# A change to a kernel

A Trainium2 kernel in raw Bass for eight cores. Each change is traced through the code before it is run; then its result is given, and at the end why.

## The inputs

From the reference program:

~~~python
kernel_name = 'mk_xattn_ffn_d4_seqx_r8_1b7636'
~~~

The reference program's inputs, by name, type and shape, before any split over the cores:

~~~text
x: float32 [8, 128, 128]
ctx_1024: float32 [8, 128, 128]
L0_xattn_in_proj_w: float32 [384, 128]
L0_xattn_in_proj_b: float32 [384]
L0_xattn_out_w: float32 [128, 128]
L0_xattn_out_b: float32 [128]
L0_ffn_ln_gamma: float32 [128]
L0_ffn_ln_beta: float32 [128]
L0_ffn_abel_w: float32 [128, 128]
L0_ffn_abel_b: float32 [128]
L0_ffn_moe_gate_w: float32 [128, 8]
L0_ffn_moe_gate_b: float32 [8]
L0_ffn_ew1: float32 [8, 128, 256]
L0_ffn_eb1: float32 [8, 256]
L0_ffn_ew2: float32 [8, 256, 128]
L0_ffn_eb2: float32 [8, 128]
L0_ffn_gens: float32 [3, 128, 128]
L0_ffn_gc_w: float32 [256, 1]
L0_ffn_gc_b: float32 [1]
L1_xattn_Wq: float32 [128, 128]
L1_xattn_bq: float32 [128]
L1_xattn_Wk: float32 [128, 128]
L1_xattn_bk: float32 [128]
L1_xattn_Wv: float32 [128, 128]
L1_xattn_bv: float32 [128]
L1_xattn_Wo: float32 [128, 128]
L1_xattn_bo: float32 [128]
L1_xattn_w1: float32 [64, 3]
L1_xattn_b1: float32 [64]
L1_xattn_w2: float32 [64, 64]
L1_xattn_b2: float32 [64]
L1_xattn_w3: float32 [1, 64]
L1_xattn_b3: float32 [1]
L1_ffn_w1: float32 [8, 512, 128]
L1_ffn_w2: float32 [8, 128, 256]
L1_ffn_router_w: float32 [8, 128]
L2_xattn_Wq: float32 [128, 128]
L2_xattn_Wk: float32 [128, 128]
L2_xattn_Wv: float32 [128, 128]
L2_xattn_Wo: float32 [128, 128]
L2_ffn_w_gate: float32 [512, 128]
L2_ffn_w_up: float32 [512, 128]
L2_ffn_w_down: float32 [128, 512]
L3_xattn_Wq: float32 [128, 512]
L3_xattn_Wkv: float32 [128, 1024]
L3_xattn_null_kv: float32 [2, 64]
L3_xattn_ln_q_g: float32 [512]
L3_xattn_ln_q_b: float32 [512]
L3_xattn_ln_out_g: float32 [512]
L3_xattn_ln_out_b: float32 [512]
L3_xattn_Wout: float32 [512, 128]
L3_ffn_gate_w: float32 [128, 8]
L3_ffn_gate_b: float32 [8]
L3_ffn_w1: float32 [8, 128, 512]
L3_ffn_b1: float32 [8, 512]
L3_ffn_w2: float32 [8, 512, 128]
L3_ffn_b2: float32 [8, 128]
~~~

## The kernel

This version passes the check below. Parts that the changes do not touch are left out, as marked.

~~~python
import concourse.bass as bass
from concourse import mybir
from contextlib import ExitStack
CORES = 8
T, D = 128, 128
NH, HD = 16, 8
GR, HG = 4, 4
E = 8
EPS = 1e-5
NEG = -1.0e30
LOG_T_MIN, LOG_T_MAX = -2.302585092994046, 2.302585092994046
LN2 = 0.6931471805599453
# ... lines 13 to 17 left out
ROOT = 177.0 ** 0.5
X3 = 2.0 / 3.0
X1, X2 = X3 * (1 + ROOT) / 88, X3 * (1 + ROOT) / 352
X4, X5 = (-271 + 29 * ROOT) / (315 * X3), 11 * (-1 + ROOT) / (1260 * X3)
X6, X7 = 11 * (-9 + ROOT) / (5040 * X3), (89 - ROOT) / (5040 * X3 ** 2)
Y2 = (857 - 58 * ROOT) / 630
CONST_COLS = dict(ident=128, iota8=8, mask4=4, ind16=16, causal_q=128, causal_k=128)
PARAM_COLS = dict(
    l0_wq=128, l0_wk=128, l0_wv=128, l0_bq=1, l0_bk=1, l0_bv=1,
# ... lines 27 to 32 left out
LOADS = [("l0_wq", "l0_bv"), ("l0_wo", "gc_b"), ("l1_wq", "l1_gate"), ("l2_wq", "null_v"), ("l2_wg", "l2_wd"),
# ... lines 34 to 43 left out
CONST_AT, CONST_N = places(CONST_COLS)
PARAM_AT, PARAM_N = places(PARAM_COLS)
ROW_AT, ROW_N = places(ROW_COLS)
def build(nc, x_in, ctx_in, gens_in, consts_in, params_in, rows_in, moe0_in, moe1_in, moe2_in, out):
# ... lines 48 to 52 left out
    with ctx:
# ... lines 54 to 58 left out
        ctxT = sb("ctxT", [D, T])
        consts = sb("consts", [128, CONST_N])
        params = sb("params", [128, PARAM_N])
        rows = sb("rows", [1, ROW_N])
        moe0 = sb("moe0", [128, E * sum(MOE_W[0])])
        moe1 = sb("moe1", [128, E * sum(MOE_W[1])])
        moe2 = sb("moe2", [128, E // 2 * sum(MOE_W[2])])
        assert E * sum(MOE_W[0]) == E // 2 * sum(MOE_W[2])
        def experts_of(tile, m):
            return tile[:].rearrange("p (e n) -> p e n", n=sum(MOE_W[m]))
# ... lines 69 to 73 left out
        gen, gen2, lift, mid, high, scaled, pw = [early[:, k].rearrange("p (a g n) -> p a g n", a=2, g=3) for k in range(7)]
        pws = [pw, lift]
        late = early[:].rearrange("p k n -> p (k n)")
        def const(name):
            at, n = CONST_AT[name]
            return consts[:, at:at + n]
        def par(name, lo=0, n=None):
            at, width = PARAM_AT[name]
            return params[:, at + lo:at + (width if n is None else lo + n)]
        def row(name, lo=0, n=None):
            at, width = ROW_AT[name]
            return rows[:, at + lo:at + (width if n is None else lo + n)]
# ... lines 86 to 98 left out
        kT = sb("kT", [D, 3, T])
        V = sb("V", [T, 3, D])
        Km = sb("Km", [D, HG * T])
# ... lines 102 to 105 left out
        def head_columns(half, first):
            at = half * 8 * 128 + first
# ... lines 108 to 167 left out
        o3T = blocks(Km[:])
# ... lines 169 to 175 left out
        bank = [ctx.enter_context(nc.psum_tensor(f"bank{i}", [128, 512], fp32)) for i in range(8)]
        xnT_at, q_at, oT_at, lg_at = slice(0, 128), slice(128, 256), slice(256, 384), slice(384, 384 + E)
        x_loaded, ctx_loaded, consts_loaded, masks_loaded, gens_loaded, rows_loaded, stored = [sem(n) for n in (
            "x_loaded", "ctx_loaded", "consts_loaded", "masks_loaded", "gens_loaded", "rows_loaded", "stored")]
        params_loaded = [sem(f"params_loaded{i}") for i in range(len(LOADS))]
# ... lines 181 to 186 left out
        kv_ps, k_ready, km_ready, v_ready = [sem(n) for n in ("kv_ps", "k_ready", "km_ready", "v_ready")]
# ... lines 188 to 193 left out
        gen_ps, gen2_ready, lift_ready, mid_ready, pw_ready, sq_ps, sq_ready = [sem(n) for n in (
            "gen_ps", "gen2_ready", "lift_ready", "mid_ready", "pw_ready", "sq_ps", "sq_ready")]
        turn_ready = sem("turn_ready")
        high_summed, low_summed = sem("high_summed"), sem("low_summed")
# ... lines 198 to 213 left out
        kT3_ps, kmax_ready, ekT_ready, ek_ps, ek_ready, v3_ps, v3_ready, ctx_ps, bd_ready, null_ready, null_made = [
            sem(n) for n in ("kT3_ps", "kmax_ready", "ekT_ready", "ek_ps", "ek_ready", "v3_ps", "v3_ready", "ctx_ps",
                             "bd_ready", "null_ready", "null_made")]
        lno_ps, lno_ready, q3_ps, qs_ready, qe_ready, qeT_ps, qeT_ready, o3_ps, o3_ready, o3T_ps, o3T_ready, y3_ps = [sem(n) for n in (
            "lno_ps", "lno_ready", "q3_ps", "qs_ready", "qe_ready", "qeT_ps", "qeT_ready", "o3_ps", "o3_ready", "o3T_ps", "o3T_ready", "y3_ps")]
        block = ctx.enter_context(nc.Block())
        HALVES = [slice(0, INNER // 2), slice(INNER // 2, INNER)]
        HEAD_HALVES = [slice(0, LH // 2), slice(LH // 2, LH)]
# ... lines 222 to 227 stand in the diff
        TURN = {0: 1, 1: 2, 2: 3, 3: 4, 4: 5, 6: 6, 7: 7}
        CHUNKS = [w2 // 128 for _, w2, _ in MOE_W]
        S_BANKS = [[0, 1, 2, 5], [0, 1, 2, 3], [0, 1, 2, 3]]
        UP_RING = [[0, 1], [0, 1, 5, 3], [0, 1, 2, 3]]
        DOWN_BANKS = [[2, 3, 2, 3, 2, 3, 2, 7], [6, 7, 2], [6, 7]]
        up_at = lambda m, e: bank[UP_RING[m][e % len(UP_RING[m])]]
        down_at = lambda m, e: bank[DOWN_BANKS[m][e % len(DOWN_BANKS[m])]][:, 0:D]
        AV_BANKS = [[2, 5], [5, 3], [1, 2]]
# ... lines 236 to 244 left out
        def _(sp):
            def load_params(n):
                first, last = LOADS[n]
                lo, hi = PARAM_AT[first][0], sum(PARAM_AT[last])
                sp.dma_start(params[:, lo:hi], params_in[:, lo:hi]).then_inc(params_loaded[n], 16)
            def load_experts(m):
                for i in range(E // EXPERTS_PER_LOAD):
                    e = slice(EXPERTS_PER_LOAD * i, EXPERTS_PER_LOAD * (i + 1))
                    place, to = experts_of([moe0, moe1, moe2][m], m), e
                    if m == 2 and i >= E // EXPERTS_PER_LOAD // 2:
                        sp.wait_ge(down_ps[0], E)
# ... lines 256 to 265 stand in the diff
            load_params(2)
            load_params(3)
            load_experts(0)
            sp.dma_start(consts[:, masks:CONST_N], consts_in[:, masks:CONST_N]).then_inc(masks_loaded, 16)
            load_experts(1)
            load_params(4)
            load_params(5)
            load_experts(2)
            sp.wait_ge(x_ready, 8)
            sp.dma_start(out, x[:]).then_inc(stored, 16)
            sp.wait_ge(stored, 16)
        @block.gpsimd
        def _(pool):
            steps = [0]
            def link(ins):
                steps[0] += 1
                ins.then_inc(pchain, 1)
                pool.wait_ge(pchain, steps[0])
# ... lines 284 to 294 left out
            for half in range(2):
                nc.gpsimd.memset(head_columns(half, 64 * (1 - half)), 1.0).then_inc(vz_made, 1)
            def value_columns(K):
                pool.wait_ge(v_ready, K + 1)
                if K:
                    pool.wait_ge(av_done, 2 * K)
                for half in range(2):
                    last = nc.gpsimd.tensor_copy(head_columns(half, 64 * half),
# ... lines 303 to 309 stand in the diff
                return nc.gpsimd.tensor_tensor(dst.rearrange("p (s t) -> p s t", s=HG), src.unsqueeze(1).broadcast_to([D, HG, T]),
                                               const("mask4").unsqueeze(2).broadcast_to([D, HG, T]), ALU.mult)
            def weight_quant(k):
                w = par(("l2_wg", "l2_wu", "l2_wd")[k])
                link(nc.gpsimd.tensor_scalar(wr[:, 0], w, wsc[:, 1, k:k + 1], MAGIC, ALU.mult, ALU.add))
                link(nc.gpsimd.tensor_scalar(wr[:, 1], wr[:, 0], MAGIC, 1.0, ALU.subtract, ALU.min))
                nc.gpsimd.tensor_scalar(wq[:, k, :], wr[:, 1], -1.0, None, ALU.max).then_inc(wq_ready, 1)
                pool.wait_ge(wq_ready, k + 1)
            pool.wait_ge(neghalf_made, 1)
            deviation(0)
            pool.wait_ge(consts_loaded, 16)
            pool.wait_ge(gens_loaded, 16)
            link(nc.gpsimd.tensor_scalar(flat(scaled), flat(gen), X5 / X4 * SCALED, 0.0, ALU.mult, ALU.add))
            link(nc.gpsimd.tensor_tensor(flat(high), flat(scaled), idt6, ALU.add))
# ... lines 324 to 332 stand in the diff
            pool.wait_ge(params_loaded[1], 16)
            nc.gpsimd.tensor_scalar(gammac[:], par("ln_gamma"), (1.0 + EPS) ** -0.5, None, ALU.mult).then_inc(gamma_made, 1)
            deviation(1)
            pool.wait_ge(mv_ready, 1)
            pool.wait_ge(x_ready, 1)
            link(nc.gpsimd.tensor_tensor(rstd[:, 8:9], veps[:, 8:9], neghalf[:], ALU.pow))
            link(nc.gpsimd.tensor_scalar(xres[:, 0], x[:], mv[:, 1, 0:1], rstd[:, 8:9], ALU.subtract, ALU.mult))
# ... lines 340 to 346 left out
            nc.gpsimd.tensor_copy(causq[:], const("causal_q"))
# ... lines 348 to 353 left out
            nc.gpsimd.tensor_tensor(nullpart, km[:, 3].unsqueeze(2).broadcast_to([128, BLOCKS, LD]),
                                    par("null_v").unsqueeze(1).broadcast_to([128, BLOCKS, LD]), ALU.mult).then_inc(null_made, 1)
# ... lines 356 to 365 left out
            pool.wait_ge(params_loaded[5], 16)
            nc.gpsimd.tensor_tensor(gwo, par("l3_wo").rearrange("p (j d) -> p j d", j=BLOCKS),
                                    par("lno_g").unsqueeze(2).broadcast_to([128, BLOCKS, D]), ALU.mult).then_inc(gwo_made, 1)
# ... lines 369 to 372 left out
        def _(act):
            copy = lambda dst, src: nc.scalar.activation(dst, src, ACT.Copy)
            def norm_turned(n):
                act.wait_ge(xnT_ps, TURN[n])
                src = bank[4][:, xnT_at]
                if n in (3, 7):
                    copy(rstd_row[:], src).then_inc(centred_ready, 1)
                else:
# ... lines 381 to 406 stand in the diff
                    copy(rstd_row[:], bank[RSTD_BANKS[2 * K]][:, 0:T]).then_inc(rstd_row_ready, 1)
                else:
                    act.wait_ge(q_ps, 1)
                if K == 1:
                    keys_values(2, 3)
                    act.wait_ge(q_scaled, 1)
                    nc.scalar.activation(qT[:, 0], qscaled[:], ACT.Identity, bias=par("l1_bq"),
                                         accum_out=qsum[:]).then_inc(q_ready, 1)
                    linear_keys()
                    for r in range(GR):
                        act.wait_ge(nms_ready, r + 1)
                        for h in range(HG * r, HG * (r + 1)):
                            if h == NH - 2:
                                last.then_inc(stat_half, 1)
                            last = nc.scalar.activation(Ein[:, T * h:T * (h + 1)],
                                                        bank[S_BANKS[1][r]][:, T * (h % HG):T * (h % HG + 1)],
                                                        ACT.Exp, scale=HG_SCALE, bias=nms[:, h:h + 1],
# ... lines 424 to 426 left out
                    for k in range(2):
                        act.wait_ge(mlp_ps, k + 1)
                        nc.scalar.activation(tmlp[:, k, :], bank[4][0:64, NH * k:NH * (k + 1)], ACT.Gelu,
                                             bias=par(f"t_b{k + 1}")[0:64]).then_inc(mlp_ready, 1)
# ... lines 431 to 434 left out
                    nc.scalar.activation(tinv[:], logt[:], ACT.Exp, scale=-1.0, bias=negln2[:]).then_inc(tinv_ready, 1)
                    act.wait_ge(tinv_ready, 1)
                    for h in range(HG):
                        nc.scalar.activation(Ex[:, T * h:T * (h + 1)], bank[ST_BANKS[1][0]][:, T * h:T * (h + 1)], ACT.Exp,
                                             scale=tinv[:, h:h + 1]).then_inc(head_exp_ready, 1)
                    for r in range(1, GR):
                        cols = slice(HG * T * r, HG * T * (r + 1))
                        act.wait_ge(ein_ready, r)
                        last = nc.scalar.activation(Ex[:, cols], Ein[:, cols], ACT.Exp)
# ... lines 444 to 450 stand in the diff
                            copy(gen2[:, a], bank[6 + a][:, 0:384].rearrange("p (g n) -> p g n", g=3)).then_inc(gen2_ready, 1)
                    for r in range(GR):
                        act.wait_ge(st_ps, GR * K + r + 1)
                        if K and r == 0:
                            act.wait_ge(av_done, 2 * K)
                        nc.scalar.activation(Ex[:, HG * T * r:HG * T * (r + 1)], bank[ST_BANKS[K][r]][:], ACT.Exp,
                                             scale=HG_SCALE).then_inc(exp_ready, 1)
# ... lines 458 to 462 left out
            def linear_keys():
                act.wait_ge(kmax_ready, 3)
                for j in range(BLOCKS):
                    nc.scalar.activation(EkT[:, j], bank[6][:, T * j:T * (j + 1)], ACT.Exp, bias=km[:, 1, j:j + 1],
                                         accum_out=km[:, 2, j:j + 1])
                nc.scalar.activation(km[:, 3], km[:, 0], ACT.Exp).then_inc(ekT_ready, 1)
            def experts(m):
                if m:
                    norm_turned([1, 3, 7][m])
                def router():
                    act.wait_ge(gap_ready, m + 1)
                    if m == 1:
                        nc.scalar.activation(pr[:], lg[:, 1], ACT.Exp, bias=sm[:, 1, 0:1],
# ... lines 476 to 482 left out
                for e in range(E):
# ... lines 484 to 494 left out
                    else:
                        bias_at = sum(MOE_W[m][:2])
                        for c in range(CHUNKS[m]):
                            last = nc.scalar.activation(hs[:, e % RING, 128 * c:128 * (c + 1)], src[:, 128 * c:128 * (c + 1)],
                                                        ACT.Gelu, bias=expert(m, e)[:, bias_at + c:bias_at + c + 1])
# ... lines 500 to 506 left out
                    if m == 1 and 2 <= e < 5:
                        act.wait_ge(params_loaded[4], 16)
                        nc.scalar.activation([qs, qe, o3][e - 2], par(("l2_wg", "l2_wu", "l2_wd")[e - 2]), ACT.Abs,
# ... lines 510 to 523 left out
            def linear_attention():
                norm_turned(6)
                act.wait_ge(lno_ps, 1)
                copy(lno, bank[6][:, 0:256].rearrange("p (k n) -> p k n", k=2)).then_inc(lno_ready, 1)
                for i, c in enumerate(HALVES):
                    act.wait_ge(qs_ready, i + 1)
                    nc.scalar.activation(qe[:, c], qs[:, c], ACT.Exp).then_inc(qe_ready, 1)
                for i, c in enumerate(HALVES):
                    act.wait_ge(qeT_ps, i + 1)
                    copy(qeT.rearrange("p j t -> p (j t)")[:, c], bank[QET_BANKS[i]][:, c]).then_inc(qeT_ready, 1)
                for i, c in enumerate(HALVES):
# ... lines 535 to 540 stand in the diff
            squared_half(0, 0)
            squared_half(0, 1).then_inc(sq_ready, 1)
            experts(0)
            act.wait_ge(v3_ps, 1)
            copy(V3, bank[7][:]).then_inc(v3_ready, 1)
            attention(1)
            experts(1)
            attention(2)
# ... lines 549 to 552 left out
        def _(dve):
            steps = [0]
            def link(ins):
                steps[0] += 1
                ins.then_inc(dchain, 1)
                dve.wait_ge(dchain, steps[0])
# ... lines 559 to 562 left out
            mask = const("mask4").unsqueeze(2).broadcast_to([128, HG, T])
            def layer_norm(n):
                src = out_of(n // 2) if n in (1, 3, 5) else x[:]
                link(nc.vector.bn_stats(bn[:], src))
                link(nc.vector.bn_aggr(mv[:, n], bn[:]))
                if n == 6:
                    nc.vector.tensor_scalar(xn[:, n], x[:], mv[:, n, 0:1], None, ALU.subtract).then_inc(xn_ready, 1)
                    link(nc.vector.tensor_scalar(ve3[:, 2:3], mv[:, n, 1:2], EPS, EPS, ALU.add, ALU.mult))
                    return
                shift = EPS ** 2 / (1.0 + EPS) if n == 1 else EPS
                nc.vector.tensor_scalar(veps[:, n:n + 1], mv[:, n, 1:2], shift, None, ALU.add).then_inc(veps_ready, 1)
# ... lines 574 to 580 stand in the diff
                        residual(1)
                    if n in (3, 7):
                        dve.wait_ge(rstd_ps, RSTD_ROWS[n])
                        dve.wait_ge(centred_ready, 1 if n == 3 else 2)
                        nc.vector.tensor_tensor(xnT[:, n], rstd_row[:], bank[RSTD_BANKS[n]][:, 0:T],
                                                ALU.mult).then_inc(xnT_ready, 1)
                    return
                dve.wait_ge(rstd_ready, n + 1 if n < 6 else n)
                nc.vector.tensor_scalar(xn[:, n], src, mv[:, n, 0:1], rstd[:, n:n + 1], ALU.subtract,
                                        ALU.mult).then_inc(xn_ready, 1)
            def series_fourth():
                dve.wait_ge(gens_loaded, 16)
                dve.wait_ge(gen2_ready, 2)
                nc.vector.scalar_tensor_tensor(flat(lift), flat(gen), X1 / (X2 * SCALED), flat(gen2), ALU.mult,
# ... lines 595 to 607 stand in the diff
                nc.vector.scalar_tensor_tensor(pw[:, a], bank[6 + a][:, 0:384].rearrange("p (g n) -> p g n", g=3), X4 * FOURTH,
                                               pw[:, a], ALU.mult, ALU.add).then_inc(pw_ready, 1)
            def squared(k, a=0):
                power = pws[(k + 1) % 2]
                if k < SQUARINGS - 1:
                    dve.wait_ge(sq_ps, 2 * k + a + 1)
                    last = nc.vector.tensor_copy(power[:, a], bank[6 + a][:, 0:384].rearrange("p (g n) -> p g n", g=3))
                    if a == 0:
# ... lines 616 to 622 left out
            def rotation_step(k):
                dve.wait_ge(sq_ps, 2 * SQUARINGS + k)
                nc.vector.tensor_copy([rot23, rot][k][:, 0:D], bank[6][:, 0:128]).then_inc(sq_ready, 1)
                if k == 1:
                    dve.wait_ge(sq_ready, SQUARINGS + 2)
                    nc.vector.scalar_tensor_tensor(gjunk[:, 1], rot[:, 0:D], 1.0, par("gc_m"), ALU.mult, ALU.mult,
                                                   accum_out=rot[:, D:D + 1]).then_inc(sq_ready, 1)
            def attention(K):
                layer_norm(2 * K)
                if K == 0:
                    dve.wait_ge(consts_loaded, 16)
# ... lines 634 to 650 left out
                else:
                    for r in range(GR):
                        dve.wait_ge(s_ps, GR * K + r + 1)
                        nc.vector.tensor_reduce(negmb[:, K, HG * r:HG * (r + 1)],
                                                bank[S_BANKS[K][r]][:].rearrange("p (s t) -> p s t", s=HG), AX.X, ALU.max,
                                                negate=True).then_inc(max_ready, 1)
                if K == 0:
                    series_fourth()
                for half in range(2):
                    dve.wait_ge(av_done, 2 * K + half + 1)
                    mine, other = slice(64 * half, 64 * half + 64), slice(64 - 64 * half, 128 - 64 * half)
                    link(nc.vector.reciprocal(rinv[mine], av_at(K, half)[other]))
                    last = nc.vector.tensor_tensor(oT[mine, K], av_at(K, half)[mine], rinv[mine], ALU.mult)
                    if K == 0 and half == 0:
# ... lines 665 to 671 stand in the diff
                nc.vector.tensor_copy(x[:], out_of(K)).then_inc(x_ready, 1)
            def link_x(ins):
                sums[0] += 1
                ins.then_inc(x_ready, 1)
                dve.wait_ge(x_ready, sums[0])
# ... lines 677 to 685 stand in the diff
                    for h in range(first, end):
                        e = Ein[:, T * h:T * (h + 1)]
                        last = nc.vector.scalar_tensor_tensor(Ex[:, T * h:T * (h + 1)], e, 1.0, e, ALU.mult, ALU.mult,
# ... lines 689 to 695 stand in the diff
                    link(nc.vector.tensor_reduce(negF[:, heads], scores.rearrange("p (s t) -> p s t", t=T), AX.X, ALU.max,
                                                 negate=True))
                    return nc.vector.tensor_scalar(nms[:, heads], negF[:, heads], HG_SCALE, None, ALU.mult)
                def maxima(r):
                    dve.wait_ge(s_ps, GR + r + 1)
                    maxima_of(slice(HG * r, HG * (r + 1)), bank[S_BANKS[1][r]][:]).then_inc(nms_ready, 1)
                maxima(0)
                maxima(1)
                maxima(2)
                squares(0, HG)
                maxima(3)
                squares(HG, 2 * HG)
                squares(2 * HG, 3 * HG)
                nc.vector.tensor_copy(negmb[:, 1], negF[:]).then_inc(max_ready, GR)
                nc.vector.tensor_scalar(F[:, 1], negF[:], -HG_SCALE / T, None, ALU.mult)
                squares(NH - HG, NH - 2)
# ... lines 712 to 727 left out
                for r in range(1, GR):
                    dve.wait_ge(st_ps, GR + r + 1)
                    nc.vector.tensor_tensor(Ein[:, HG * T * r:HG * T * (r + 1)].rearrange("p (s t) -> p s t", s=HG),
                                            bank[ST_BANKS[1][r]][:].rearrange("p (s t) -> p s t", s=HG),
                                            tinv[:, HG * r:HG * (r + 1)].unsqueeze(2).broadcast_to([128, HG, T]),
                                            ALU.mult).then_inc(ein_ready, 1)
                linear_context()
            def linear_key_maxima():
                dve.wait_ge(kT3_ps, 1)
                dve.wait_ge(params_loaded[3], 16)
                nc.vector.tensor_reduce(km[:, 0], bank[6][:].rearrange("p (j t) -> p j t", j=BLOCKS), AX.X,
                                        ALU.max).then_inc(kmax_ready, 1)
            def linear_key_shift():
                dve.wait_ge(kmax_ready, 1)
                link(nc.vector.tensor_tensor(km[:, 0], km[:, 0], par("null_k"), ALU.max))
                nc.vector.tensor_scalar(km[:, 1], km[:, 0], -1.0, None, ALU.mult).then_inc(kmax_ready, 1)
                dve.wait_ge(kmax_ready, 2)
                nc.vector.tensor_tensor(km[:, 0], par("null_k"), km[:, 1], ALU.add).then_inc(kmax_ready, 1)
# ... lines 746 to 750 left out
            def linear_context():
# ... lines 752 to 756 left out
                    last = nc.vector.tensor_tensor(Bs[rr], bank[6][rr].rearrange("p (j e) -> p j e", j=BLOCKS)[:, :, rr],
                                                   nullpart[rr], ALU.add)
                link(last)
                for s in range(2):
                    rr = slice(64 * s, 64 * s + 64)
                    last = nc.vector.tensor_tensor(Bd[rr, :, rr], Bs[rr],
                                                   km[rr, 4].unsqueeze(2).broadcast_to([64, BLOCKS, LD]), ALU.mult)
                last.then_inc(bd_ready, 1)
# ... lines 765 to 770 stand in the diff
                                            ALU.add).then_inc(xnT_ready, 1)
                gate_scores(m)
                lag = LAG[1]
                if m == 1:
                    for t in range(2):
                        gated_first(t)
                        gated(t)
                    top_softmax(1, lambda: gated_first(2), lambda: gated(2))
# ... lines 779 to 781 left out
                if m == 0:
                    dve.wait_ge(abel_ready, 1)
                    link(nc.vector.scalar_tensor_tensor(gjunk[:, 0], abel[:, 0], 1.0, par("gc_a"), ALU.mult, ALU.mult,
                                                        accum_out=gz[:, 0:1]))
                    nc.vector.tensor_scalar(gz[:, 1:2], gz[:, 0:1], par("gc_b"), 0.5, ALU.add, ALU.mult).then_inc(gz_ready, 1)
                for t in range(E + (lag if m == 1 else 0)):
# ... lines 788 to 792 left out
                    if e >= 0:
# ... lines 794 to 804 left out
                        elif e == 0 and m != 1:
                            nc.vector.tensor_scalar(into, down_at(m, e), w, None, ALU.mult).then_inc(acc_done[m], 1)
                        elif e < (LATE if m == 0 else E) - 1:
                            nc.vector.scalar_tensor_tensor(into, down_at(m, e), w, x[:] if e == 0 else before, ALU.mult,
                                                           ALU.add).then_inc(acc_done[m], 1)
                        elif m == 0:
# ... lines 811 to 817 left out
                    elif m == 0 and e < 2 * SQUARINGS - 3:
# ... lines 819 to 848 left out
            def gate_scores(m):
# ... lines 850 to 855 left out
                else:
                    link(nc.vector.tensor_tensor(lg[:, m], src, par("l0_gate_b" if m == 0 else "l3_gate_b"), ALU.add))
                    link(nc.vector.max(mx[:, m], lg[:, m]))
                    nc.vector.tensor_tensor(s[:, 0:1], mx[:, m, 1:2], mx[:, m, 0:1], ALU.subtract).then_inc(gap_ready, 1)
            def top_softmax(m, first, second):
# ... lines 861 to 863 left out
                first()
# ... lines 865 to 869 left out
            def gate_weights(m, first=None, second=None):
                s = sm[:, m]
                found = signal(nc.vector.max_index(ix[:, m], mx[:, m], lg[:, m]))
                if first:
                    first()
# ... lines 875 to 932 left out
            def linear_attention():
                layer_norm(6)
                dve.wait_ge(params_loaded[5], 16)
# ... lines 936 to 942 left out
                for i, c in enumerate(HALVES):
                    last = nc.vector.scalar_tensor_tensor(qg[:, 0, c], bank[i][:, c], mv3[:, 0, 0:1], par("lnq_g")[:, c],
# ... lines 945 to 947 left out
                normed = [signal(nc.vector.scalar_tensor_tensor(qg[:, 1, c], qg[:, 0, c], rs3[:, 0:1], par("lnq_b")[:, c], ALU.mult,
# ... lines 949 to 953 left out
                for i, h in enumerate(HEAD_HALVES):
                    dve.wait_ge(dchain, topped[i])
                    nc.vector.tensor_tensor(heads(qs)[:, h], heads(qg[:, 1])[:, h],
                                            qh[:, 0, h].unsqueeze(2).broadcast_to([T, LH // 2, LD]),
# ... lines 958 to 961 left out
                for i, h in enumerate(HEAD_HALVES):
                    dve.wait_ge(o3_ps, i + 1)
                    nc.vector.tensor_tensor(heads(o3)[:, h], heads(bank[O3_BANKS[i]][:])[:, h],
                                            qh[:, 2, h].unsqueeze(2).broadcast_to([T, LH // 2, LD]), ALU.mult).then_inc(o3_ready, 1)
# ... lines 966 to 978 left out
            dve.wait_ge(params_loaded[1], 16)
# ... lines 980 to 987 left out
        def _(pe):
            mm = nc.tensor.matmul
            def keys_values(K, ps):
                wk, wv = par(f"l{K}_wk"), par(f"l{K}_wv")
                if K == 0:
                    pe.wait_ge(ctx_loaded, 16)
                    pe.wait_ge(params_loaded[0], 16)
                mm(bank[ps][:, 0:128], wk, ctxT[:], start=True, stop=True)
                mm(bank[ps][:, 128:256], ctxT[:], wv, start=True, stop=True).then_inc(kv_ps, 1)
            def turn_norm(n):
                pe.wait_ge(xn_ready, n + 1)
                nc.tensor.transpose(bank[4][:, xnT_at], xn[:, n], ident).then_inc(xnT_ps, 1)
            def scale_row(n):
                pe.wait_ge(rstd_ready, n + 1 if n < 6 else n)
                mm(bank[RSTD_BANKS[n]][:, 0:T], rstd[:, n:n + 1].broadcast_to([T, D]), ident, start=True,
                   stop=True).then_inc(rstd_ps, 1)
            def attention(K):
# ... lines 1005 to 1010 stand in the diff
                    scale_row(2 * K)
                pe.wait_ge(xnT_ready, TURN[2 * K])
                mm(bank[4][:, q_at], par(f"l{K}_wq"), xnT[:, 2 * K], start=True, stop=True).then_inc(q_ps, 1)
                if K == 1:
                    keep_clock(4, 5)
                if K == 0:
                    pe.wait_ge(gens_loaded, 16)
                    product_half(gen, gen, 6, 0).then_inc(gen_ps, 1)
# ... lines 1019 to 1021 left out
                def scores(r):
                    rr = slice(32 * r, 32 * r + 32)
                    dst = bank[S_BANKS[K][r]]
                    mm(dst[:], qT[rr, K // 2], Km[rr], start=K < 2, stop=True).then_inc(s_ps, 1)
                def scores_turned(*groups):
                    for s in range(HG):
                        cols = slice(T * s, T * (s + 1))
                        for r in groups:
                            rr = slice(32 * r, 32 * r + 32)
                            mm(bank[ST_BANKS[K][r]][:, cols], Km[rr, cols], qT[rr, K // 2], start=K < 2 and s == 0,
                               stop=True, skip_group_check=True)
                def less_maxima(r):
                    pe.wait_ge(max_ready, g + r + 1)
                    dst = bank[ST_BANKS[K][r]]
                    for s in range(HG):
                        h = HG * r + s
                        last = mm(dst[:, T * s:T * (s + 1)], negmb[:, K, h:h + 1].broadcast_to([T, T]), identb[:],
                                  start=False, stop=True, skip_group_check=True)
                    last.then_inc(st_ps, 1)
                def values(r):
# ... lines 1042 to 1045 left out
                    for h in range(HG * r, HG * (r + 1)):
# ... lines 1047 to 1054 left out
                pe.wait_ge(km_ready, K + 1)
                if K == 1:
# ... lines 1057 to 1068 left out
                    keep_clock(2, 5)
                    pe.wait_ge(feat_ready, 1)
                    for a in range(3):
                        last = mm(bank[4][0:64, 0:NH], par("t_w1", 64 * a, 64), F[:, a], start=a == 0, stop=a == 2)
                    last.then_inc(mlp_ps, 1)
                    pe.wait_ge(mlp_ready, 1)
                    mm(bank[4][0:64, NH:2 * NH], par("t_w2")[0:64], tmlp[:, 0], start=True, stop=True).then_inc(mlp_ps, 1)
                    keep_clock(1, 5)
                    mm(bank[5][:, 0:NH], ones[0:1], par("t_b3")[0:1].broadcast_to([1, NH]), start=True, stop=False)
                    pe.wait_ge(mlp_ready, 2)
                    mm(bank[5][:, 0:NH], par("t_w3")[0:64], tmlp[:, 1], start=False, stop=True).then_inc(mlp_ps, 1)
# ... lines 1080 to 1085 left out
                    keep_clock(2, 3)
                    for r in range(GR):
                        values(r)
                elif K == 0:
# ... lines 1090 to 1094 left out
                    for k in range(3):
                        last = nc.tensor.transpose(bank[7][:, 128 * k:128 * (k + 1)], gen2[:, 0, k, :], ident)
                    last.then_inc(gen_ps, 1)
# ... lines 1098 to 1106 left out
                    product(gen2, lift, 6).then_inc(gen_ps, 1)
# ... lines 1108 to 1120 left out
                    values(2)
                    values(3)
                if K < 2:
                    pe.wait_ge(rows_loaded, 16)
                    pe.wait_ge(params_loaded[1], 16)
                    mm(out_of(K), par(f"l{K}_bv").broadcast_to([D, T]), par(f"l{K}_wo"), start=True, stop=False)
                    mm(out_of(K), ones[0:1, 0:T], row(f"l{K}_bo"), start=False, stop=False)
                pe.wait_ge(x_loaded, 16) if K == 0 else pe.wait_ge(x_ready, 2 * K)
# ... lines 1129 to 1138 stand in the diff
                mm(bank[ST_BANKS[2][r]][:], identb[:], causk[:].unsqueeze(1).broadcast_to([128, HG, T]), start=True, stop=True)
            def keep_clock(n, ps=7):
                for _ in range(n):
                    mm(bank[ps][:, 0:128], ones[:], ones[:], start=True, stop=True)
            def linear_keys():
                pe.wait_ge(params_loaded[3], 16)
                for j in range(BLOCKS):
                    last = mm(bank[6][:, T * j:T * (j + 1)], par("l3_wk", 128 * j, 128), ctxT[:], start=True, stop=True)
                last.then_inc(kT3_ps, 1)
            def linear_values():
                pe.wait_ge(params_loaded[3], 16)
                mm(bank[7][:], ctxT[:], par("l3_wv"), start=True, stop=True).then_inc(v3_ps, 1)
            def product_half(left, right, ps, a):
                for k in range(3):
                    last = mm(bank[ps + a][:, 128 * k:128 * k + 128], left[:, 1 - a, k, :], right[:, a, k, :], start=True,
                              stop=True)
                return last
            def product(left, right, ps):
                product_half(left, right, ps, 0)
                return product_half(left, right, ps, 1)
            def squaring(k, halves=(0,)):
                power = pws[k % 2]
                if k:
                    pe.wait_ge(sq_ready, k)
                else:
                    pe.wait_ge(pw_ready, 2)
                if k < SQUARINGS - 1:
                    for a in halves:
                        product_half(power, power, 6, a).then_inc(sq_ps, 1)
                else:
                    for a, i in ((1, 0), (1, 1), (0, 2)):
                        last = mm(bank[6 + a][:, 128 * i:128 * i + 128], power[:, 1 - a, i, :], power[:, a, i, :], start=True,
                                  stop=True)
                    last.then_inc(sq_ps, 1)
# ... lines 1173 to 1177 left out
            def rotation_step(k):
                pe.wait_ge(sq_ready, SQUARINGS + k)
                mm(bank[6][:, 0:128], pw[:, 1, 1 - k, :], pw[:, 0, 2, :] if k == 0 else rot23[:], start=True,
                   stop=True).then_inc(sq_ps, 1)
            def experts(m):
                n = [1, 3, 7][m]
                turn_norm(n)
                if m:
# ... lines 1186 to 1192 stand in the diff
                    mm(bank[4][:, lg_at], xnT[:, n], par(["l0_gate", "l1_gate", "l3_gate"][m]), start=True,
                       stop=True).then_inc(lg_ps, 1)
                if m == 0:
# ... lines 1196 to 1201 stand in the diff
                        pe.wait_ge(moe_loaded[m][e // EXPERTS_PER_LOAD], 16)
                    if e >= ring:
                        pe.wait_ge(h_ready[m], e - ring + 1)
                    for c in range(w1 // 128):
                        cols = slice(128 * c, 128 * (c + 1))
                        last = mm(up_at(m, e)[:, cols], expert(m, e)[:, cols], xnT[:, n], start=True, stop=True)
                    last.then_inc(up_ps[m], 1)
                def down(e):
# ... lines 1210 to 1222 left out
                def router_turned():
                    pe.wait_ge(wgt_ready, m + 1)
                    if m == 0:
                        pe.wait_ge(abel_ready, 1)
                        for i in range(2):
                            mm(bank[4][:, T * i:T * (i + 1)], wgt[:, 0, LATE + i:LATE + i + 1].broadcast_to([T, D]), ident,
                               start=True, stop=True)
                    nc.tensor.transpose(bank[4][0:E, oT_at], wgt[:, m], ident).then_inc(wT_ps, 1)
                def second_biases():
                    pe.wait_ge(wT_ready, 1 if m == 0 else 2)
                    mm(bank[5][:, 0:D], wT[:], par("l0_b2" if m == 0 else "l3_b2")[0:E], start=True, stop=True).then_inc(bias_ps, 1)
                lag = LAG[m]
                for t in range(E + lag):
# ... lines 1236 to 1245 left out
                    if m == 0 and t < 2 * SQUARINGS - 3:
                        (turned if t % 2 else squaring)((t + 2) // 2 if t % 2 == 0 else (t + 1) // 2)
                    elif m == 0 and t < 2 * SQUARINGS - 1:
# ... lines 1249 to 1261 left out
            def bit_ffn():
                pe.wait_ge(xq_ready, 1)
                nc.tensor.transpose(bank[4][:].bitcast(bf16)[:, 0:T], xq[:], identb[:]).then_inc(xqT_ps, 1)
                keep_clock(1)
# ... lines 1266 to 1269 left out
                keep_clock(14)
# ... lines 1271 to 1275 left out
                keep_clock(2)
# ... lines 1277 to 1282 left out
            def linear_attention():
                turn_norm(6)
                keep_clock(2)
                pe.wait_ge(params_loaded[5], 16)
                pe.wait_ge(xnT_ready, TURN[6])
                for i, c in enumerate(HALVES):
                    mm(bank[i][:, c], xnT[:, 6], par("l3_wq")[:, c], start=True, stop=True).then_inc(q3_ps, 1)
                pe.wait_ge(gwo_made, 1)
                for j in range(BLOCKS):
                    mm(bank[6][:, 0:128], par("lno_b", j, 1).broadcast_to([128, T]), par("l3_wo", 128 * j, 128),
# ... lines 1293 to 1296 left out
                keep_clock(9)
# ... lines 1298 to 1303 left out
                keep_clock(1)
# ... lines 1305 to 1310 left out
                keep_clock(1)
                for j in range(BLOCKS):
                    cols = slice(128 * j, 128 * (j + 1))
                    pe.wait_ge(o3_ready, j // 2 + 1)
                    turned = nc.tensor.transpose(bank[O3T_BANKS[j // 2]][:, cols], o3[:, cols], ident)
                    if j % 2:
                        turned.then_inc(o3T_ps, 1)
                keep_clock(1)
                for j in range(BLOCKS):
                    pe.wait_ge(o3T_ready, j // 2 + 1)
# ... lines 1321 to 1332 stand in the diff
            keys_values(2, 3)
            attention(1)
            keep_clock(5)
            experts(1)
            pe.wait_ge(caus_made, 1)
            for r in (0, 1, 3):
                causal(r)
# ... lines 1340 to 1345 left out
            keep_clock(10)
            bit_ffn()
            keep_clock(6)
            linear_attention()
            keep_clock(7)
            experts(2)
def kernel(**inputs):
# ... lines 1353 to 1361 left out
    def wide(v, k=128):
        return np.broadcast_to(np.reshape(v, (1, -1)), (k, v.size))
# ... lines 1364 to 1372 left out
    p["l0_bq"], p["l0_bk"], p["l0_bv"] = col(b[0:D]), col(b[D:2 * D]), col(b[2 * D:])
# ... lines 1374 to 1383 left out
    p["t_w3"] = pad(np.broadcast_to(g["L1_xattn_w3"].T, (64, 128)))
# ... lines 1385 to 1395 left out
    params = np.concatenate([p[name] for name in PARAM_COLS], axis=1)
# ... lines 1397 to 1400 left out
    c = dict(ident=np.eye(128), iota8=np.broadcast_to(np.arange(8), (128, 8)),
             mask4=(part[:, None] // HD % HG == np.arange(HG)), ind16=(part[:, None] // HD == np.arange(NH)),
             causal_q=np.where(part[None, :] > part[:, None], NEG, 0.0),
             causal_k=np.where(part[:, None] > part[None, :], NEG, 0.0))
    consts = np.concatenate([c[name].astype(np.float32) for name in CONST_COLS], axis=1)
    def first(w1):
# ... lines 1407 to 1413 left out
    shared = dict(
        gens_in=np.stack([gens, gens.transpose(0, 2, 1)]).transpose(2, 0, 1, 3),
        consts_in=consts, params_in=params, rows_in=rows,
        moe0_in=np.concatenate([first(g["L0_ffn_ew1"]), second(g["L0_ffn_ew2"]), first_bias(g["L0_ffn_eb1"])], axis=2),
        moe1_in=np.concatenate([first(g["L1_ffn_w1"].transpose(0, 2, 1)), second(g["L1_ffn_w2"].transpose(0, 2, 1))], axis=2),
        moe2_in=np.concatenate([first(g["L3_ffn_w1"]), second(g["L3_ffn_w2"]), first_bias(g["L3_ffn_b1"])], axis=2))
    shared = {k: np.ascontiguousarray(a) for k, a in shared.items()}
    in_maps = [dict(x_in=np.ascontiguousarray(g["x"][i]), ctx_in=np.ascontiguousarray(g["ctx_1024"][i].T), **shared)
# ... lines 1422 to 1428 left out
~~~

## The check

Each version is built for the chip and then run in the instruction-level simulator with its race detector on. The run must end, and the outputs must be finite and agree with the reference within bounds. A version can fail by a data race, a semaphore race, a deadlock, NaN or inf, wrong values, a read of memory that it has not written, or a refusal by the build. The simulator fills memory that was never written with NaN and refuses most reads of bytes that still belong to an earlier tile.

## Change 1, to the kernel above

~~~diff
--- before.py
+++ after.py
@@ -222,6 +222,7 @@
         QET_BANKS, O3_BANKS, O3T_BANKS = [1, 0], [2, 4], [3, 1]
         SCALED = 2.0 ** -SQUARINGS
         FOURTH = X2 * SCALED ** 4
+        masks = CONST_AT["causal_q"][0]
         idt6 = ident.unsqueeze(1).broadcast_to([128, 6, 128])
         def flat(a):
             return a.rearrange("p a g n -> p (a g) n")
@@ -256,10 +257,6 @@
                         place, to = experts_of(moe0, 2), slice(e.start - E // 2, e.stop - E // 2)
                     sp.dma_start(place[:, to, :], moe_in[m][:, e, :]).then_inc(moe_loaded[m][i], 16)
             sp.dma_start(x[:], x_in).then_inc(x_loaded, 16)
-            masks = CONST_AT["causal_q"][0]
-            sp.dma_start(ctxT[:], ctx_in).then_inc(ctx_loaded, 16)
-            load_params(0)
-            sp.dma_start(consts[:, 0:masks], consts_in[:, 0:masks]).then_inc(consts_loaded, 16)
             sp.dma_start(gen, gens_in).then_inc(gens_loaded, 16)
             sp.dma_start(rows[:], rows_in).then_inc(rows_loaded, 16)
             load_params(1)
@@ -303,7 +300,7 @@
                                                  V[:, K, 64 * half:64 * half + 64].rearrange("p (h d) -> p h d", d=HD))
                 last.then_inc(vz_ready, 1)
             def head_keys(K):
-                pool.wait_ge(k_ready, K + 1)
+                pool.wait_ge(k_ready, K)
                 pool.wait_ge(st_ps, GR * K)
                 in_group(Km[:], kT[:, K]).then_inc(km_ready, 1)
             def in_group(dst, src):
@@ -324,9 +321,9 @@
             value_columns(0)
             pool.wait_ge(gen2_ready, 2)
             link(nc.gpsimd.tensor_scalar(flat(scaled), flat(gen2), X6 / X4 * SCALED ** 2, 0.0, ALU.mult, ALU.add))
-            link(nc.gpsimd.tensor_tensor(flat(high), flat(scaled), flat(high), ALU.add))
-            nc.gpsimd.tensor_scalar(flat(scaled), flat(gen), SCALED, 0.0, ALU.mult, ALU.add).then_inc(high_summed, 1)
+            nc.gpsimd.tensor_tensor(flat(high), flat(scaled), flat(high), ALU.add).then_inc(high_summed, 1)
             pool.wait_ge(high_summed, 1)
+            link(nc.gpsimd.tensor_scalar(flat(scaled), flat(gen), SCALED, 0.0, ALU.mult, ALU.add))
             link(nc.gpsimd.tensor_tensor(flat(pw), flat(scaled), idt6, ALU.add))
             link(nc.gpsimd.tensor_scalar(flat(scaled), flat(gen2), Y2 * SCALED ** 2, 0.0, ALU.mult, ALU.add))
             nc.gpsimd.tensor_tensor(flat(pw), flat(scaled), flat(pw), ALU.add).then_inc(low_summed, 1)
@@ -381,26 +378,19 @@
                     copy(xnT[:, n], src).then_inc(xnT_ready, 1)
             def keys_values(K, ps):
                 act.wait_ge(kv_ps, K + 1)
-                if K == 0:
-                    act.wait_ge(params_loaded[0], 16)
                 if K == 1:
                     act.wait_ge(params_loaded[2], 16)
                 if K == 2:
                     copy(kT[:, K], bank[ps][:, 0:128]).then_inc(k_ready, 1)
-                elif K == 1:
+                else:
                     nc.scalar.activation(kT[:, K], bank[ps][:, 0:128], ACT.Identity, bias=par(f"l{K}_bk"),
                                          accum_out=ksum[:]).then_inc(k_ready, 1)
-                else:
-                    nc.scalar.activation(kT[:, K], bank[ps][:, 0:128], ACT.Identity, bias=par(f"l{K}_bk")).then_inc(k_ready, 1)
-                if K:
-                    values_copied(K, ps)
+                values_copied(K, ps)
             def values_copied(K, ps):
                 copy(V[:, K], bank[ps][:, 128:256]).then_inc(v_ready, 1)
             def attention(K):
                 if K != 1:
                     norm_turned(2 * K)
-                if K == 0:
-                    keys_values(0, 3)
                 src = bank[4][:, q_at]
                 if K:
                     act.wait_ge(rstd_ps, RSTD_ROWS[2 * K])
@@ -444,7 +434,9 @@
                         last.then_inc(exp_ready, 2 if r == 1 else 1)
                 else:
                     if K == 0:
+                        act.wait_ge(params_loaded[0], 16)
                         nc.scalar.activation(qT[:, 0], src, ACT.Identity, bias=par("l0_bq")).then_inc(q_ready, 1)
+                        act.wait_ge(km_ready, 1)
                         values_copied(0, 3)
                         for a in range(2):
                             act.wait_ge(gen_ps, a + 1)
@@ -535,6 +527,11 @@
                     act.wait_ge(o3T_ps, i + 1)
                     copy(o3T.rearrange("p j t -> p (j t)")[:, c], bank[O3T_BANKS[i]][:, c]).then_inc(o3T_ready, 1)
                 act.preload_act_table(ACT.Gelu)
+            first, last = LOADS[0]
+            lo, hi = PARAM_AT[first][0], sum(PARAM_AT[last])
+            act.dma_start(consts[:, 0:masks], consts_in[:, 0:masks]).then_inc(consts_loaded, 16)
+            act.dma_start(ctxT[:], ctx_in).then_inc(ctx_loaded, 16)
+            act.dma_start(params[:, lo:hi], params_in[:, lo:hi]).then_inc(params_loaded[0], 16)
             act.preload_act_table(ACT.Exp)
             attention(0)
             keys_values(1, 2)
@@ -574,7 +571,7 @@
                 if n == 1:
                     nc.vector.tensor_scalar(veps[:, 8:9], mv[:, 1, 1:2], EPS, None, ALU.add).then_inc(mv_ready, 1)
                     residual(0)
-                    series_sum(1)
+                    series_sum(0)
                 if n in (2, 3, 4, 5, 7):
                     nc.vector.tensor_scalar(xn[:, n], src, mv[:, n, 0:1], None, ALU.subtract).then_inc(xn_ready, 1)
                     if n == 3:
@@ -595,13 +592,17 @@
                                                ALU.add).then_inc(lift_ready, 1)
             def halves(ps):
                 return [(a, bank[ps + a][:, 0:384].rearrange("p (g n) -> p g n", g=3)) for a in range(2)]
+            def series_mid(a):
+                return nc.vector.scalar_tensor_tensor(mid[:, a], gen2[:, a], X3 * SCALED ** 2 / FOURTH, halves(6)[a][1], ALU.mult,
+                                                      ALU.add)
+            def series_high(a):
+                return nc.vector.scalar_tensor_tensor(high[:, a], halves(6)[a][1], X7 / X4 * FOURTH, high[:, a], ALU.mult, ALU.add)
             def series_eighth():
                 dve.wait_ge(gen_ps, 3)
                 dve.wait_ge(high_summed, 1)
-                for a, fourth in halves(6):
-                    nc.vector.scalar_tensor_tensor(mid[:, a], gen2[:, a], X3 * SCALED ** 2 / FOURTH, fourth, ALU.mult, ALU.add)
-                    last = nc.vector.scalar_tensor_tensor(high[:, a], fourth, X7 / X4 * FOURTH, high[:, a], ALU.mult, ALU.add)
-                last.then_inc(mid_ready, 1)
+                series_mid(1)
+                series_high(0)
+                series_mid(0).then_inc(mid_ready, 1)
             def series_sum(a):
                 dve.wait_ge(gen_ps, 4 + a)
                 dve.wait_ge(low_summed, 1)
@@ -665,7 +666,7 @@
                         series_eighth()
                 last.then_inc(oT_ready, 1)
                 if K == 0:
-                    series_sum(0)
+                    series_high(1).then_inc(mid_ready, 1)
                 dve.wait_ge(out_ps, K + 1)
             def residual(K):
                 sums[0] += 1
@@ -677,9 +678,10 @@
             sums = [0]
             def masked_keys():
                 dve.wait_ge(params_loaded[0], 16)
-                dve.wait_ge(k_ready, 1)
-                nc.vector.tensor_tensor(Km[:].rearrange("p (s t) -> p s t", s=HG), kT[:, 0].unsqueeze(1).broadcast_to([D, HG, T]),
-                                        mask, ALU.mult).then_inc(km_ready, 1)
+                dve.wait_ge(kv_ps, 1)
+                nc.vector.scalar_tensor_tensor(Km[:].rearrange("p (s t) -> p s t", s=HG),
+                                               bank[3][:, 0:128].unsqueeze(1).broadcast_to([D, HG, T]), par("l0_bk"), mask,
+                                               ALU.add, ALU.mult).then_inc(km_ready, 1)
             def statistics():
                 def squares(first, end):
                     dve.wait_ge(stat_half, 1) if end == NH - 2 else dve.wait_ge(stat_ready, (end - 1) // HG + 1)
@@ -689,7 +691,7 @@
                                                               accum_out=zsum[:, 1, h:h + 1])
                     return last
                 dve.wait_ge(q_ready, 2)
-                dve.wait_ge(k_ready, 2)
+                dve.wait_ge(k_ready, 1)
                 link(nc.vector.tensor_scalar(F[:, 0], const("ind16"), qsum[:], ksum[:], ALU.mult, ALU.mult))
                 nc.vector.tensor_scalar(F[:, 0], F[:, 0], HG_SCALE / (T * T), None, ALU.mult)
                 def maxima_of(heads, scores):
@@ -765,6 +767,7 @@
             def experts(m):
                 layer_norm([1, 3, 7][m])
                 if m == 0:
+                    series_sum(1)
                     dve.wait_ge(xnT_ps, TURN[1])
                     dve.wait_ge(gamma_made, 1)
                     nc.vector.tensor_scalar(xnT[:, 1], bank[4][:, xnT_at], gammac[:], par("ln_beta"), ALU.mult,
@@ -1005,6 +1008,7 @@
                 g = GR * K
                 turn_norm(2 * K)
                 if K == 0:
+                    keep_clock(3)
                     keys_values(0, 3)
                 else:
                     keep_clock(1, 5)
@@ -1129,10 +1133,12 @@
                 mm(out_of(K), ident, x[:], start=K == 2, stop=False)
                 if K == 0:
                     pe.wait_ge(mid_ready, 1)
-                    for a in range(2):
-                        product_half(mid, high, 6, a).then_inc(gen_ps, 1)
+                    product_half(mid, high, 6, 0).then_inc(gen_ps, 1)
                 pe.wait_ge(oT_ready, K + 1)
                 mm(out_of(K), oT[:, K], par(f"l{K}_wo"), start=False, stop=True).then_inc(out_ps, 1)
+                if K == 0:
+                    pe.wait_ge(mid_ready, 2)
+                    product_half(mid, high, 6, 1).then_inc(gen_ps, 1)
             def causal(r):
                 mm(bank[S_BANKS[2][r]][:], identb[:], causq[:].unsqueeze(1).broadcast_to([128, HG, T]), start=True, stop=False)
             def causal_turned(r):
@@ -1186,7 +1192,7 @@
                     scale_row(n)
                     keep_clock(1)
                 else:
-                    squaring(0, (1,))
+                    squaring(0)
                 pe.wait_ge(xnT_ready, TURN[n])
                 w1 = MOE_W[m][0]
                 def router():
@@ -1196,6 +1202,7 @@
                     router()
                     mm(bank[5][:, 0:128], ones[0:1, 0:T], row("abel_b"), start=True, stop=False)
                     mm(bank[5][:, 0:128], xnT[:, n], par("abel_w"), start=False, stop=True).then_inc(abel_ps, 1)
+                    squaring(0, (1,))
                 def up(e):
                     ring = len(UP_RING[m])
                     if e % EXPERTS_PER_LOAD == 0:
@@ -1321,12 +1328,11 @@
                     last = mm(bank[5][:, 0:128], o3T[:, j], gwo[:, j], start=j == 0, stop=j == BLOCKS - 1)
                 last.then_inc(y3_ps, 1)
             pe.wait_ge(ones_made, 1)
-            keep_clock(17)
+            keep_clock(10)
             pe.wait_ge(consts_loaded, 16)
             attention(0)
             pe.wait_ge(params_loaded[2], 16)
             keys_values(1, 2)
-            squaring(0)
             experts(0)
             linear_keys()
             linear_values()
~~~

### Trace

1. Inventory, in diff order.
 - `masks` moves to build scope. Three SP loads (ctxT, params group 0, consts below the masks) leave SP.
 - Pool: `head_keys` waits `k_ready` K instead of K+1. `high_summed` moves to the second write of `high`, before `scaled` is rewritten.
 - ACT: `keys_values(0, 3)` goes, with its k_ready increment. The `params_loaded[0]` wait moves before qT, and a `km_ready` 1 wait goes before `values_copied(0, 3)`. ACT issues the three loads.
 - DVE: `series_sum(0)` moves into `layer_norm(1)` and `series_sum(1)` into `experts(0)`. `series_eighth` is split, with `series_high(1)` after oT raising `mid_ready` to 2. `masked_keys` reads bank 3 directly. `statistics` waits k_ready 1.
 - PE: `keep_clock(3)` on bank 7, product half 1 after the output matmul, `squaring(0)` in `experts(0)` with half 1 after abel, and 10 warm-up matmuls instead of 17.

2. Loads. Do all readers wait on semaphores that are still raised?
 - `act.dma_start(...)` adds 16 to each of `consts_loaded`, `ctx_loaded` and `params_loaded[0]`, once each.
 - PE waits consts before `attention(0)`, and ctx and params in `keys_values(0, 3)`. DVE waits consts in `attention` and params in `masked_keys`. Pool waits consts. ACT waits params before `bias=par("l0_bq")`.
 - The Trainium skill on DMA says ACT and SP queues both generate descriptors in hardware, and that only the full 16 means the data has landed. Each load has its own semaphore and each wait asks for 16.
 - The slices `0:masks` and `masks:CONST_N` are disjoint. `first`, `last`, `lo`, `hi` are names at the ACT function's level, and the printed nested functions assign their own `last`. Closed.

3. k_ready count. Formerly 1, 2, 3 for K=0, 1, 2; now K=1 gives 1 and K=2 gives 2.
 - `head_keys(1)` waits 1 and `head_keys(2)` waits 2, each the increment that follows its kT write. `statistics` needs ksum from K=1 and waits 1.
 - `accum_out=ksum[:]` now stands in the `else`, which only K=1 reaches, since the K=0 call is gone.
 - Any wait on k_ready in left-out lines cannot be judged. The printed ones agree.

4. The new masked keys. `scalar_tensor_tensor(Km, bank[3][:, 0:128] broadcast, l0_bk, mask, add, mult)`.
 - Shapes are [128,4,128] on all sides. One tensor is in PSUM and one in SBUF, and the scalar is [128,1]. The one-PSUM-input limit in the Trainium skill's PSUM page is met.
 - The value is (k + bk)·mask, the same as before.
 - `dve.wait_ge(kv_ps, 1)` follows both writes to bank 3, because the increment sits on the second matmul and matmuls finish in order.
 - Does ACT read bank 3 at the same time? ACT waits `km_ready` 1 before the V copy. Could Pool supply that 1? `head_keys(1)` needs k_ready 1, which ACT raises only in `keys_values(1, 2)`, after this wait. So only DVE can.
 - That wait also carries kv_ps to ACT, which no longer waits on it directly.
 - A later PE write to bank 3 ordered by v_ready also follows the DVE read, since v_ready comes after km_ready on ACT.

5. Does this start-up chain hang? DVE makes xn[0] in `layer_norm(0)`. PE transposes, runs `keep_clock(3)`, then keys_values. ACT copies xnT, PE makes q, ACT makes qT, then waits km_ready. DVE raises km_ready with no need of ACT beyond the loads, which ACT issues before any wait. The chain ends. Bank 7 receives its first product later in PE order, so the warm-up there destroys nothing.

6. Pool `scaled` and `high`. The add into `high` reads `scaled` and raises high_summed, Pool waits 1, then rewrites `scaled` under `link`, and `pw` reads it after. DVE waits high_summed 1, which still covers the final `high`. Closed.

7. The split series. gen_ps is 3 after `product(gen2, lift, 6)`: 1 for half 0, 2 for the transposes that ACT copies from bank 7, 3 for the product.
 - `product_half(mid, high, 6, 0)` uses mid[:,1] and high[:,0] and writes bank 6.
 - Before `mid_ready` 1, DVE runs `series_mid(1)` from bank 7, `series_high(0)` from bank 6 and `series_mid(0)` from bank 6. Both operands exist and both bank 6 reads precede the increment.
 - DVE then reads bank 7 for `series_high(1)` while PE may write bank 6. These are different banks.
 - Half 1 uses mid[:,0] and high[:,1], writes bank 7, and waits `mid_ready` 2, which is raised by the last bank 7 read. Between product 3 and that wait, PE's printed lines put nothing in bank 7.
 - Is high[:,1] updated once only? Yes: `series_high(a)` is called with 0 and 1 once each.

8. Cycle check. DVE raises oT_ready, runs `series_high(1)` without waiting for PE, and then waits out_ps 1. PE waits oT_ready, raises out_ps 1, and then waits mid_ready 2. There is no cycle.

9. Sums. gen_ps reaches 4 with half 0 and 5 with half 1. `series_sum(0)` waits 4 in `layer_norm(1)`, and `series_sum(1)` waits 5 in `experts(0)`. pw_ready goes 1, then 2.
 - DVE sends xn[1] before `series_sum(1)`, so PE's `turn_norm(1)` can run. PE then waits pw_ready 2 in `squaring(0)`.
 - pw_ready 2 depends on half 1, already issued by PE. DVE waits xnT_ps only after `series_sum(1)`. No hang.

10. Squaring order. Half 0 gives sq_ps 1 in bank 6. PE then waits xnT_ready 2, runs the router and abel, and half 1 gives sq_ps 2 in bank 7.
 - ACT runs its two `squared_half(0, ·)` calls before `experts(0)`, so could PE need ACT before half 1? xnT[:,1] comes from DVE, with rstd and gammac from Pool. The printed router and abel matmuls wait for nothing from ACT.
 - `squared_half` is left out; by the printed ping-pong its target is `lift`, whose last PE reader raised gen_ps 3. Half 1 reads `pw`, so an early write to lift[:,0] harms nothing.
 - Bank 6 and 7 overwrites follow pw_ready 2, after both DVE reads. Bank 5 for abel follows DVE's reads for oT.

11. Weighing. Counts, banks and operands agree in every changed place. The riskiest new access is DVE's direct read of bank 3 beside ACT's V copy; `act.wait_ge(km_ready, 1)` closes it. The residue is a left-out k_ready wait or bank use. The forecast is that the version passes.

Verdict before the run: it passes the check (chance of passing: 88 in 100).

### Result

The version passed the check. It also gave the right result on a Trainium2 chip.

## Why change 1 passed

A near version failed with a data race:

~~~text
PsumBankConflict: PSUM bank conflict (core 0): PE WRITE(bank6) and the earlier DVE READ(bank6) both use PSUM bank 6, partitions 0-31, and nothing orders them: the earlier instruction is DVE instruction #16 and engine PE is only synchronized with DVE instructions through #15.
Prior Instruction I-468 : DVE TensorScalarPtr out=[dt.float32@early_set+2304:[[5376, 128], [1, 384]]] in=[dt.float32@early_set+768:[[5376, 128], [1, 384]], 6299.716964172836, dt.float32@bank6_set:[[512, 128], [1, 384]]] op0=AluOpType.mult reverse0=False op1=AluOpType.add reverse1=False apply_transpose=False is_tensor_scalar_addr=False is_scalar_tensor_tensor=True is_tensor_tensor_scan=False negate_second_output=False 
[cut]
~~~

From that version to this one:

~~~diff
--- before.py
+++ after.py
@@ -594,8 +594,8 @@
                 return [(a, bank[ps + a][:, 0:384].rearrange("p (g n) -> p g n", g=3)) for a in range(2)]
             def series_mid(a):
-                nc.vector.scalar_tensor_tensor(mid[:, a], gen2[:, a], X3 * SCALED ** 2 / FOURTH, halves(6)[a][1], ALU.mult, ALU.add)
+                return nc.vector.scalar_tensor_tensor(mid[:, a], gen2[:, a], X3 * SCALED ** 2 / FOURTH, halves(6)[a][1], ALU.mult,
+                                                      ALU.add)
             def series_high(a):
-                nc.vector.scalar_tensor_tensor(high[:, a], halves(6)[a][1], X7 / X4 * FOURTH, high[:, a], ALU.mult,
-                                               ALU.add).then_inc(mid_ready, 1)
+                return nc.vector.scalar_tensor_tensor(high[:, a], halves(6)[a][1], X7 / X4 * FOURTH, high[:, a], ALU.mult, ALU.add)
             def series_eighth():
                 dve.wait_ge(gen_ps, 3)
@@ -603,5 +603,5 @@
                 series_mid(1)
                 series_high(0)
-                series_mid(0)
+                series_mid(0).then_inc(mid_ready, 1)
             def series_sum(a):
                 dve.wait_ge(gen_ps, 4 + a)
@@ -667,5 +667,5 @@
                 last.then_inc(oT_ready, 1)
                 if K == 0:
-                    series_high(1)
+                    series_high(1).then_inc(mid_ready, 1)
                 dve.wait_ge(out_ps, K + 1)
             def residual(K):
~~~

The easiest place to break was the handover of bank 6 from DVE to PE. In `series_eighth` DVE reads bank 6 twice, in `series_high(0)` and then in `series_mid(0)`. PE overwrites the bank with `product_half(mid, high, 6, 0)` after `pe.wait_ge(mid_ready, 1)`. Here `series_mid(0).then_inc(mid_ready, 1)` puts the count on the later read, so the wait covers both.

In the near version the increment sat inside `series_high`, one instruction earlier. PE was then "only synchronized with DVE instructions through #15". The reported DVE instruction #16 reads `bank6_set` with the scalar 6299.7 and adds. It has the shape of `series_mid(0)`: bank 6 is the second tensor, and the result goes to another slice of the early buffer. The message prints the PE side only as a write to bank 6. It is product half 0: the printed PE code writes bank 6 there, directly after the `mid_ready` 1 wait, which in the near version orders PE only behind `series_high(0)`.

The second handover has the same form. `series_high(1).then_inc(mid_ready, 1)` is the last DVE read of bank 7, and PE waits `mid_ready` 2 before half 1.

The deciding rule is the message's: a write and an earlier read of one bank by two engines must be ordered. The Trainium skill's PSUM page agrees, and counts a collision by bank and quadrant.

The trace in hindsight. The forecast was right. Step 7 decided it: it placed both bank 6 reads before the first `mid_ready` increment and the last bank 7 read at the second, which is exactly what the near version lacked at its first handover. Step 10 guessed at `squared_half` ("by the printed ping-pong its target is `lift`"), and step 3 left unseen k_ready waits open. Steps 7 and 9 took the middle gen_ps counts with some lines left out. The pass shows that none of these doubts is a fault the check finds, and the chip's result was right as well.

To carry over. When a group of reads of one PSUM bank is split or reordered, check that the increment the overwriting engine waits for sits on the last read in issue order, on a later compute instruction or drain of the reading engine, or on an instruction issued after a wait that covers that read, separately for each bank.
